# A change to a kernel

A Trainium2 kernel in raw Bass. Each change is traced through the code before it is run; then its result is given, and at the end why.

## The inputs

From the reference program:

~~~python
kernel_name = 'mk_macaron_d2_jaxref_r4_fb6e44'
~~~

The reference program's inputs, by name, type and shape:

~~~text
L0_attn_x: float32 [4, 1024, 256]
L0_attn_W_attn: float32 [768, 256]
L0_attn_W_proj: float32 [256, 256]
L0_ffn_kernel: float32 [256, 256]
L0_ffn_bias: float32 [256]
L0_ffn_a: float32 [256, 16]
L0_ffn_b: float32 [16, 256]
L1_attn_W_qkv: float32 [768, 256]
L1_attn_W_out: float32 [256, 256]
L1_attn_b_out: float32 [256]
L1_ffn_r1_w: float32 [128, 262]
L1_ffn_r1_b: float32 [128]
L1_ffn_r2_w: float32 [32, 128]
L1_ffn_w_up: float32 [32, 1024, 256]
L1_ffn_w_down: float32 [32, 256, 512]
L1_ffn_a_up: float32 [16, 256, 256]
L1_ffn_a_down: float32 [16, 256, 128]
~~~

## The kernel

This version passes the check below. Parts that the changes do not touch are left out, as marked.

~~~python
import itertools
from contextlib import ExitStack
import concourse.bass as bass
from concourse import mybir
ALU = mybir.AluOpType
ACT = mybir.ActivationFunctionType
F32 = mybir.dt.float32
BF16 = mybir.dt.bfloat16
I32 = mybir.dt.int32
AX_X = mybir.AxisListType.X
RMAX = bass.bass_isa.ReduceOp.max
P = 128
BATCH, SEQ, C = 4, 1024, 256
TOKENS = BATCH * SEQ
# ... lines 15 to 17 left out
GROUP = GT * P
# ... lines 19 to 25 left out
    def sb(self, name, shape, dt=F32):
        return self.ctx.enter_context(self.nc.sbuf_tensor(f"{self.name}_{name}", shape, dt))
    def sem(self, name):
        self.sems.append(self.nc.alloc_semaphore(name=f"{self.name}_{name}"))
        return self.sems[-1]
# ... lines 31 to 36 left out
        self.eng, self.sem, self.base, self.n = eng, sem, 0, 0
# ... lines 38 to 47 left out
def setup(nc, s, w_dram, b_dram, a_dram, lora_b_dram, x_dram):
    st = Stage(nc, "setup")
    sb, sem = st.sb, st.sem
# ... lines 51 to 65 left out
    with nc.Block(no_gpsimd_drain=True) as block:
        @block.sync
        def _(sp):
# ... lines 69 to 71 left out
            sp.dma_start(bias_raw[:], b_dram.rearrange("(o c) -> o c", o=1).broadcast_to([P, C])).then_inc(lora_in, 16)
# ... lines 73 to 91 left out
        def _(v):
# ... lines 93 to 97 left out
            nc.vector.tensor_copy(s.identb[:], s.ident[:]).then_inc(ident_bf, 1)
# ... lines 99 to 144 left out
def ffn(nc, s, name):
# ... lines 146 to 148 left out
    sem = st.sem
# ... lines 150 to 152 left out
    with nc.Block(no_gpsimd_drain=True) as block:
        @block.gpsimd
        def _(pool):
            pool.wait_ge(var_made, 1)
            rstd_of(nc, s).then_inc(rstd_made, 1)
            with pool.Fori(0, TURNS) as i:
                for b in range(2):
                    pool.wait_ge(normed, 2 * i + b + 1)
                    xg = s.x[:, bass.ds((2 * i + b) * GT, GT), :]
                    nc.gpsimd.tensor_tensor(xg, xg, s.ffn_bias[:].rearrange("p (o c) -> p o c", o=1)
                                            .broadcast_to([P, GT, C]), ALU.add).then_inc(biased, 1)
# ... lines 164 to 229 left out
def alloc_shared(nc, s):
# ... lines 231 to 238 left out
    s.identb = nc.alloc_sbuf_tensor("ident_bf16", [P, P], BF16)
    s.ffn_w = nc.alloc_sbuf_tensor("ffn_w", [P, CC, C], F32)
    s.ffn_bias = nc.alloc_sbuf_tensor("ffn_bias", [P, C], F32)
    s.ps = nc.alloc_psum_tensor("psum", [P, 8, 512], F32)
HEADS, HD = 16, 16
QUAD = 4
QUADS = HEADS // QUAD
BT = SEQ // P
# ... lines 247 to 253 left out
MROW = len(Q_PARTS) * HD
class Use:
    def __init__(self, bank, n, per):
        self.bank, self.n, self.per = bank, n, per
    def before(self, turn):
        return turn * self.per[self.bank] + self.n + 1
    def after(self, turn):
        return turn * self.per[self.bank] + self.n + 2
class Banks:
    def __init__(self, st):
        self.full = [st.sem(f"bank{b}_full") for b in range(8)]
        self.taken = [st.sem(f"bank{b}_taken") for b in range(8)]
# ... lines 266 to 273 left out
def attention(nc, s, wqkv_dram, wproj_dram, router_drams):
    o = Shared()
    o.st = Stage(nc, "attn")
    sb = o.st.sb
    o.v_aug = sb("v_aug", [P, BATCH * SC * HEADS * (HD + 1) + HD])
    o.tail_l = sb("tail_l", [P, BATCH, BT, HEADS])
    o.mask_ts = sb("mask_ts", [P, 2, P], BF16)
    o.mask_st = sb("mask_st", [P, 2 * P], BF16)
# ... lines 282 to 284 left out
    o.q_parts = nc.dram_tensor("q_parts", (BATCH, NPART, C, SEQ), BF16, kind="Internal").ap()
    o.k_parts = nc.dram_tensor("k_parts", (BATCH, NPART, C, SETS), BF16, kind="Internal").ap()
    o.v_tails = nc.dram_tensor("v_tails", (BATCH, P, BT, C), F32, kind="Internal").ap()
# ... lines 288 to 290 left out
def values_of(o, b, j):
    n = HEADS * (HD + 1)
    at = (b * SC + j) * n
    return o.v_aug[:, at:at + n].rearrange("p (h d) -> p h d", d=HD + 1)
def load_quad(sp, o, n, k_hat, q_hat, landed):
    b, q = n // QUADS, n % QUADS
    rows = slice(q * QUAD * HD, (q + 1) * QUAD * HD)
    for i, part in enumerate(K_PARTS):
        sp.dma_start(k_hat[i * HD:(i + 1) * HD], o.k_parts[b, part, rows].rearrange("(h d) t -> d h t", d=HD)).then_inc(landed, 16)
    for i, part in enumerate(Q_PARTS):
        sp.dma_start(q_hat[i * HD:(i + 1) * HD], o.q_parts[b, part, rows].rearrange("(h d) t -> d h t", d=HD)).then_inc(landed, 16)
def attention_front(nc, s, o, wqkv_dram):
    st = Stage(nc, "attnf")
    sb, sem = st.sb, st.sem
# ... lines 305 to 316 left out
    v_tail = sb("v_tail", [P, BT, C])
    mask_f = prod[:, 0, 0:2 * P]
    row_keep = sb("row_keep", [P, 2])
    head_sum = sb("head_sum", [P, HEADS // CC])
    banks = Banks(st)
    full, taken = banks.full, banks.taken
# ... lines 323 to 331 left out
    for b in range(BATCH):
# ... lines 333 to 335 left out
        if b + 1 < BATCH:
# ... lines 337 to 354 left out
    with nc.Block(no_gpsimd_drain=True) as block:
        @block.sync
        def _(sp):
            banks.start(sp)
            sp.dma_start(w[:], wqkv_dram.rearrange("(k p) f -> p k f", p=P)).then_inc(w_in, 16)
            for b in range(BATCH):
# ... lines 361 to 371 left out
                sp.dma_start(o.v_tails[b], v_tail[:]).then_inc(vt_out, 16)
# ... lines 373 to 375 left out
            for z in range(2):
                sp.wait_ge(q_out[z], 16 * NPART * BATCH // 2)
                sp.wait_ge(k_out[z], 16 * NPART * BATCH // 2)
            sp.wait_ge(vt_out, 16 * BATCH)
            sp.wait_ge(first_in, 16 * (len(K_PARTS) + len(Q_PARTS)))
        @block.gpsimd
        def _(pool):
# ... lines 383 to 386 left out
            for level in range(7):
                n, size, at = 64 >> level, 4 << level, P - (P >> level)
                for half in range(2):
                    v = mask_f[:, half * P + at:half * P + at + n]
                    chain.link(nc.gpsimd.affine_select(out=v, in_=v, compare_op=ALU.is_ge, fill=MASKED,
                                                       base=half * P - size + 1, pattern=[[-size, n]],
                                                       channel_multiplier=1))
            for half in range(2):
                v = mask_f[:, half * P + P - 1:half * P + P]
                nc.gpsimd.affine_select(out=v, in_=v, compare_op=ALU.is_ge, fill=MASKED, base=half * P - 2 * P + 1,
# ... lines 397 to 401 left out
            chain.link(nc.gpsimd.affine_select(out=row_keep[:, 0:1], in_=row_keep[:, 0:1], compare_op=ALU.is_ge,
                                               fill=0.0, base=P - 2, pattern=[[0, 1]], channel_multiplier=-1))
            chain.link(nc.gpsimd.affine_select(out=o.tail_count[:, BT - 1:BT], in_=o.tail_count[:, BT - 1:BT],
                                               compare_op=ALU.is_ge, fill=2.0, base=P - 2, pattern=[[0, 1]],
                                               channel_multiplier=-1))
            chain.link(nc.gpsimd.affine_select(out=head_sum[:], in_=head_sum[:], compare_op=ALU.is_ge, fill=0.0,
                                               base=0, pattern=[[-HD, HEADS // CC]], channel_multiplier=1))
            chain.link(nc.gpsimd.affine_select(out=head_sum[:], in_=head_sum[:], compare_op=ALU.is_ge, fill=0.0,
                                               base=HD - 1, pattern=[[HD, HEADS // CC]], channel_multiplier=-1))
            end = BATCH * SC * HEADS * (HD + 1)
            nc.gpsimd.memset(o.v_aug[:, end:end + HD], 0.0)
            for b in range(BATCH):
                for j in range(SC):
                    ones = nc.gpsimd.tensor_copy(values_of(o, b, j)[:, :, HD:HD + 1],
                                                 row_keep[:, j % 2:j % 2 + 1].rearrange("p (o n) -> p o n", o=1)
                                                 .broadcast_to([P, HEADS, 1]))
            ones.then_inc(const_made, 1)
            pool.wait_ge(const_made, 1)
            for b in range(BATCH):
# ... lines 421 to 434 left out
        def _(v):
# ... lines 436 to 495 left out
            nc.vector.tensor_copy(o.mask_st[:], s.ps[:, 7, 0:2 * P]).then_inc(mask_taken, 1)
            for b in range(BATCH):
                z = b % 2
                if b + 1 < BATCH:
# ... lines 500 to 506 left out
                nc.vector.tensor_copy(o.tail_l[:, b].rearrange("p t h -> p (t h)"),
                                      s.ps[:, u.bank, 0:BT * HEADS]).then_inc(taken[u.bank], 1)
        @block.tensor
        def _(pe):
# ... lines 511 to 526 left out
            def batch(b):
# ... lines 528 to 535 left out
                if b + 1 < BATCH:
# ... lines 537 to 557 left out
                pe.wait_ge(taken[u.bank], u.before(0))
                for k in range(BT):
                    for f in range(CC):
                        at = k * HEADS + f * (HEADS // CC)
                        ins = nc.tensor.matmul(s.ps[:, u.bank, at:at + HEADS // CC], prod[:, f, k * P:(k + 1) * P],
                                               head_sum[:], start=True, stop=True)
                ins.then_inc(full[u.bank], 1)
            pe.wait_ge(w_in, 16)
            turn(0)
            pe.wait_ge(mask_made, 2)
            for half in range(2):
                ins = nc.tensor.transpose(s.ps[:, 7, half * P:(half + 1) * P], mask_f[:, half * P:(half + 1) * P], s.ident[:])
            ins.then_inc(mask_turned, 1)
            pe.wait_ge(mask_taken, 1)
            pe.wait_ge(const_made, 1)
            for b in range(BATCH):
                batch(b)
        @block.scalar
        def _(act):
            def evac(u, out, src, scale=None):
                act.wait_ge(full[u.bank], u.after(0))
                if scale is None:
                    ins = nc.scalar.copy(out, src)
                else:
                    ins = nc.scalar.activation(out, src, ACT.Copy, scale=scale)
                ins.then_inc(taken[u.bank], 1)
            def turned(b):
                if b >= 2:
                    act.wait_ge(sets_made, b - 1)
                    act.wait_ge(tails_made, b - 1)
                for g in range(BG):
                    for c in range(CC):
                        evac(u_T[b, g, c], xnT[:, b % 2, c, g * GROUP:(g + 1) * GROUP], s.ps[:, u_T[b, g, c].bank, :])
            turned(0)
            act.wait_ge(const_made, 1)
            for b in range(BATCH):
                z = b % 2
                if b >= 2:
                    act.wait_ge(q_split, NPART * (b - 1))
                    for g in range(BG):
                        for f in range(CC):
                            act.wait_ge(taken[u_kt[b - 2, g, f].bank], u_kt[b - 2, g, f].after(0))
                for g in range(BG):
                    for f in range(CC):
                        u = u_q[b, g, f]
                        evac(u, qT[:, z, f, g * GROUP:(g + 1) * GROUP], s.ps[:, u.bank, :], HD ** -0.5)
                if b + 1 < BATCH:
                    turned(b + 1)
                if b >= 1:
                    act.wait_ge(vt_out, 16 * b)
                for k in range(BT // 2):
                    u = u_vt[b, k]
                    evac(u, v_tail[:, 2 * k:2 * k + 2, :].rearrange("p k c -> p (k c)"), s.ps[:, u.bank, :])
                if b >= 1:
                    act.wait_ge(k_split, NPART * b)
                for f in range(CC):
                    evac(u_k[b, f], kT[:, f, :], s.ps[:, u_k[b, f].bank, :])
                for j in range(SC):
                    u = u_v[b, j]
                    evac(u, values_of(o, b, j)[:, :, 0:HD], s.ps[:, u.bank, 0:C].rearrange("p (h d) -> p h d", d=HD),
                         row_keep[:, j % 2:j % 2 + 1])
    st.close()
def attention_main(nc, s, o, wproj_dram, router_drams):
    st = Stage(nc, "attnm")
    sb, sem = st.sb, st.sem
    RQ, NPROB = 5, 8
    NQ = BATCH * QUADS
    q_hat = [o.q_first] + [sb(f"q_hat{r}", [P, QUAD, SEQ], BF16) for r in range(1, RQ)]
    k_hat = [o.k_first] + [sb(f"k_hat{r}", [P, QUAD, SETS], BF16) for r in range(1, RQ)]
    v_tail = sb("v_tail", [P, 2, BT, C])
    top = sb("top", [P, 2, BT, HEADS])
    tail_p = sb("tail_p", [P, 2, BT, HEADS])
    m_res = sb("m_res", [P, BT, QUAD])
    m_part = sb("m_part", [P, 2, BT, NPART * QUAD], BF16)
    mT = sb("mT", [NPART * QUAD, 2, SEQ], BF16)
    prob = sb("prob", [P, NPROB, GROUP])
    oT = sb("oT", [P, 2, QUADS, SEQ])
    tail_v = sb("tail_v", [P, 2, C])
    on = sb("on", [P, 2, C])
    onT = sb("onT", [P, 2, CC, P])
# ... lines 638 to 645 stand in the diff
        for b in range(BATCH - 1):
            first = NI * (QUADS * b + QUADS + 2) + 10
            for k in range(BT):
                at[first + 8 * k] = ("O1", b, k, None)
                at[first + 8 * k + 4] = ("O2", b, k, None)
                at[first + 8 * k + 6] = ("O3", b, k, None)
        return at
    def steps():
        at = backs()
        for i in range(NQ + 2):
            a = [("A", i, h, t) for h in range(QUAD) for t in range(len(A_TILES))] if i < NQ else []
            b = [("B", i - 2, h, t) for t in range(len(B_BLOCKS)) for h in range(QUAD)] if i >= 2 else []
            for n in range(NI):
                if n == 6 and 1 <= i <= NQ:
                    yield ("MT", i - 1, None, None)
                    if i % QUADS == 0:
                        yield ("TE", i // QUADS - 1, None, None)
                if n == 10 and 1 <= i <= NQ and i % QUADS == 0:
                    yield ("TW", i // QUADS - 1, None, None)
                if a:
                    yield a[n]
                if b:
                    yield b[n]
                if NI * i + n in at:
                    yield at[NI * i + n]
            if a:
                yield ("M", i, None, None)
    STEPS = list(steps())
    banks = Banks(st)
    full, taken = banks.full, banks.taken
    u_a, u_b, u_o, u_m, u_ot, u_ont, u_out, na, nb = {}, {}, {}, {}, {}, {}, {}, 0, 0
    for kind, q, h, t in STEPS:
        if kind == "A":
            u_a[q, h, t] = banks.use(na % (5 if q < 2 else 2))
            na += 1
        elif kind == "B":
            u_b[q, h, t] = banks.use(2 + nb % 3 if q < NQ - 2 else nb % 5)
            nb += 1
            if h == 0 and t in (0, 2):
                u_o[q, t // 2] = banks.use(5 + t // 2)
        elif kind == "MT":
            u_m[q] = banks.use(7)
        elif kind == "O1":
            u_ot[q, h] = banks.use(7)
        elif kind == "O2":
            u_ont[q, h] = banks.use(7)
        elif kind == "O3":
            u_out[q, h] = banks.use(7)
    LAST = BATCH - 1
    for k in range(BT):
# ... lines 696 to 701 stand in the diff
    m_in = [sem(f"m_in{z}") for z in range(2)]
    vt_in = [sem(f"vt_in{z}") for z in range(2)]
    HAT = 16 * (len(K_PARTS) + len(Q_PARTS))
    with nc.Block(no_gpsimd_drain=True) as block:
        @block.sync
        def _(sp):
            banks.start(sp)
            def load(n):
                r = n % RQ
                if n >= RQ:
                    for h in range(QUAD):
                        u = u_b[n - RQ, h, len(B_BLOCKS) - 1]
                        sp.wait_ge(taken[u.bank], u.after(0))
                load_quad(sp, o, n, k_hat[r], q_hat[r], hat_in[r])
            def maxima(n):
                sp.wait_ge(taken[7], u_m[n].after(0))
                for part in range(NPART):
                    sp.dma_start(q_hat[n % RQ][MROW + part:MROW + part + 1], mT[part * QUAD:(part + 1) * QUAD, n % 2, :]).then_inc(m_in[n % 2], 16)
            def tails(b):
                if b >= 2:
                    sp.wait_ge(tailv_made, BT * (b - 1))
                sp.dma_start(v_tail[:, b % 2], o.v_tails[b]).then_inc(vt_in[b % 2], 16)
            for n in range(1, RQ - 1):
                load(n)
            sp.dma_start(wp[:], wproj_dram.rearrange("(k p) f -> p k f", p=P)).then_inc(wp_in, 16)
            router.load(sp)
            for i in range(1, NQ + 1):
                maxima(i - 1)
                if i % QUADS == 2:
                    tails(i // QUADS)
                if i + RQ - 2 < NQ:
                    load(i + RQ - 2)
        @block.gpsimd
        def _(pool):
# ... lines 736 to 754 stand in the diff
            def highest(n, h, t):
                u, tiles = u_a[n, h, t], A_TILES[t]
                width = (tiles[0] // 2 + 1) * P
                v.wait_ge(full[u.bank], u.after(0))
                hh = n % QUADS * QUAD + h
                nc.vector.tensor_reduce(top[:, n // QUADS % 2, tiles[0]:tiles[-1] + 1, hh:hh + 1],
                                        s.ps[:, u.bank, 0:len(tiles) * width].rearrange("p (t n) -> p t n", n=width),
                                        AX_X, ALU.max).then_inc(taken[u.bank], 1)
            def maxima(n):
                b, q, z = n // QUADS, n % QUADS, n // QUADS % 2
                for t in range(-5, 0):
                    u = u_a[n, QUAD - 1, len(A_TILES) + t]
                    v.wait_ge(taken[u.bank], u.after(0))
                heads = slice(q * QUAD, (q + 1) * QUAD)
                mp = m_part[:, n % 2].rearrange("p t (n h) -> p t n h", n=NPART)
                chain.link(nc.vector.tensor_tensor(top[:, z, :, heads], top[:, z, :, heads], o.tail_l[:, b, :, heads], ALU.max))
                if n >= 2:
                    v.wait_ge(full[7], u_m[n - 2].after(0))
                chain.link(nc.vector.tensor_scalar(mp[:, :, 0], top[:, z, :, heads], -1.0, None, ALU.mult))
                chain.link(nc.vector.scalar_tensor_tensor(out=m_res[:], in0=top[:, z, :, heads], scalar=-1.0,
                                                          in1=mp[:, :, 0], op0=ALU.mult, op1=ALU.subtract))
                chain.link(nc.vector.tensor_copy(mp[:, :, 1], m_res[:]))
                nc.vector.tensor_tensor(mp[:, :, 2], m_res[:], mp[:, :, 1], ALU.subtract).then_inc(m_split, 1)
                if q == QUADS - 1:
                    if b >= 2:
                        v.wait_ge(tailv_made, BT * (b - 1))
                    nc.vector.tensor_tensor(tail_p[:, z], o.tail_l[:, b], top[:, z], ALU.subtract).then_inc(tl_ready, 1)
                v.wait_ge(m_split, n + 1)
            def weigh(b):
                z = b % 2
                v.wait_ge(tail_exp, b + 1)
                nc.vector.tensor_tensor(tail_p[:, z], tail_p[:, z], o.tail_count[:].rearrange("p (t o) -> p t o", o=1)
                                        .broadcast_to([P, BT, HEADS]), ALU.mult).then_inc(weighted, 1)
                v.wait_ge(weighted, b + 1)
            def normal(b, k):
                u = u_ot[b, k]
                by_head = s.ps[:, u.bank, :].rearrange("p (h d) -> p h d", d=32)
                v.wait_ge(full[u.bank], u.after(0))
                chain.link(nc.vector.tensor_tensor(den[:, k % 2], by_head[:, :, HD], tail_p[:, b % 2, k, :], ALU.add))
                v.wait_ge(tailv_made, BT * b + k + 1)
                n = BT * b + k
                if n >= 2:
                    before = u_ont[(n - 2) // BT, (n - 2) % BT]
                    v.wait_ge(full[before.bank], before.after(0))
                nc.vector.tensor_tensor(on[:, k % 2].rearrange("p (h d) -> p h d", d=HD), by_head[:, :, 0:HD],
                                        tail_v[:, k % 2].rearrange("p (h d) -> p h d", d=HD),
                                        ALU.add).then_inc(taken[u.bank], 1)
                chain.link(nc.vector.reciprocal(den[:, k % 2], den[:, k % 2]))
                v.wait_ge(taken[u.bank], u.after(0))
                nc.vector.tensor_tensor(on[:, k % 2].rearrange("p (h d) -> p h d", d=HD),
                                        on[:, k % 2].rearrange("p (h d) -> p h d", d=HD),
                                        den[:, k % 2].rearrange("p (h o) -> p h o", o=1).broadcast_to([P, HEADS, HD]),
                                        ALU.mult).then_inc(on_made, 1)
            def update(b, k):
                u = u_out[b, k]
                v.wait_ge(full[u.bank], u.after(0))
                xk = s.x[:, BT * b + k, :]
                nc.vector.tensor_tensor(xk, xk, s.ps[:, u.bank, 0:C], ALU.add).then_inc(taken[u.bank], 1)
                v.wait_ge(taken[u.bank], u.after(0))
                nc.vector.bn_stats(s.stats[:, BT * b + k, :], xk)
            for kind, n, h, t in STEPS:
                if kind == "A":
                    highest(n, h, t)
                elif kind == "M":
                    maxima(n)
                elif kind == "TW":
                    weigh(n)
                elif kind == "O1":
                    normal(n, h)
                elif kind == "O3":
                    update(n, h)
                    if (n, h) == (0, BT - 1):
                        router.fold_mean(nc, v)
            for k in range(BT):
                normal(LAST, k)
                if k >= 1:
                    update(LAST, k - 1)
            update(LAST, BT - 1)
        @block.tensor
        def _(pe):
            def scores_a(n, h, t):
                u, r = u_a[n, h, t], n % RQ
                pe.wait_ge(taken[u.bank], u.before(0))
                for i, tile in enumerate(A_TILES[t]):
                    width = (tile // 2 + 1) * P
                    out = s.ps[:, u.bank, i * width:(i + 1) * width]
                    nc.tensor.matmul(out[:, width - P:width], s.identb[:], o.mask_ts[:, tile % 2, :], start=(i == 0), stop=False,
                                     skip_group_check=True)
                    ins = nc.tensor.matmul(out, q_hat[r][0:MROW, h, tile * P:(tile + 1) * P], k_hat[r][0:MROW, h, 0:width],
                                           start=False, stop=True, skip_group_check=True)
                ins.then_inc(full[u.bank], 1)
# ... lines 846 to 857 stand in the diff
                if j == 0:
# ... lines 859 to 865 stand in the diff
                                           skip_group_check=True)
                ins.then_inc(full[u.bank] if t in (1, 5) else probs_used, 1)
            def turn_m(n):
                pe.wait_ge(m_split, n + 1)
                pe.wait_ge(taken[7], u_m[n].before(0))
                dst = s.ps[0:NPART * QUAD, 7, :].bitcast(BF16)
                for k in range(BT):
                    ins = nc.tensor.transpose(dst[:, k * P:(k + 1) * P], m_part[:, n % 2, k, :], s.identb[:])
                ins.then_inc(full[7], 1)
            def out_turn(b, k):
                u = u_ot[b, k]
                if k == 0:
                    for g in range(BG):
                        made = u_o[QUADS * b + QUADS - 1, g]
                        pe.wait_ge(taken[made.bank], made.after(0))
                pe.wait_ge(taken[u.bank], u.before(0))
                for q in range(QUADS):
                    ins = nc.tensor.transpose(s.ps[:, u.bank, q * P:(q + 1) * P], oT[:, b % 2, q, k * P:(k + 1) * P], s.ident[:])
                ins.then_inc(full[u.bank], 1)
            def on_turn(b, k):
                u = u_ont[b, k]
                pe.wait_ge(on_made, BT * b + k + 1)
                pe.wait_ge(taken[u.bank], u.before(0))
                for c in range(CC):
                    ins = nc.tensor.transpose(s.ps[:, u.bank, c * P:(c + 1) * P], on[:, k % 2, c * P:(c + 1) * P], s.ident[:])
                ins.then_inc(full[u.bank], 1)
            def project(b, k):
                u = u_out[b, k]
                if (b, k) == (0, 0):
                    pe.wait_ge(wp_in, 16)
                pe.wait_ge(taken[u_ont[b, k].bank], u_ont[b, k].after(0))
                pe.wait_ge(taken[u.bank], u.before(0))
                for c in range(CC):
                    ins = nc.tensor.matmul(s.ps[:, u.bank, 0:C], onT[:, k % 2, c, :], wp[:, c, :], start=(c == 0), stop=(c == CC - 1))
                ins.then_inc(full[u.bank], 1)
            pending = None
            for kind, n, h, t in STEPS:
                if kind == "A":
                    if h == 0 and t == 0 and n > 0:
                        pe.wait_ge(hat_in[n % RQ], HAT * (n // RQ + (n % RQ > 0)))
                    scores_a(n, h, t)
                elif kind == "B":
                    if h == 0 and t == 0:
                        pe.wait_ge(m_in[n % 2], 16 * NPART * (n // 2 + 1))
                        if n == 0:
                            pe.wait_ge(ones_made, 1)
                    scores_b(n, h, t)
                    if h == QUAD - 1:
                        if pending:
                            values(*pending)
                        pending = (n, t)
                elif kind == "MT":
                    turn_m(n)
                elif kind == "O1":
                    out_turn(n, h)
                elif kind == "O2":
                    on_turn(n, h)
                elif kind == "O3":
                    project(n, h)
            values(*pending)
            out_turn(LAST, 0)
            for k in range(BT):
                if k + 1 < BT:
                    out_turn(LAST, k + 1)
                on_turn(LAST, k)
                project(LAST, k)
        @block.scalar
        def _(act):
            def evac(u, out, src):
                act.wait_ge(full[u.bank], u.after(0))
                nc.scalar.copy(out, src).then_inc(taken[u.bank], 1)
            def take_o(n, t):
                if t in (1, 5):
                    g = t // 4
                    b, q = n // QUADS, n % QUADS
                    if b >= 2 and q == 0:
                        for k in range(BT):
                            read = u_ot[b - 2, k]
                            act.wait_ge(full[read.bank], read.after(0))
                    evac(u_o[n, g], oT[:, b % 2, q, g * GROUP:(g + 1) * GROUP], s.ps[:, u_o[n, g].bank, :])
# ... lines 946 to 953 left out
            for kind, n, h, t in STEPS:
                if kind == "B":
# ... lines 956 to 963 left out
                    u, i, at = u_b[n, h, t], B_ORDER[n, h, t], B_BLOCKS[t][2]
                    act.wait_ge(full[u.bank], u.after(0))
                    nc.scalar.activation(prob[:, i % NPROB, at:GROUP], s.ps[:, u.bank, at:GROUP],
# ... lines 967 to 971 left out
                elif kind == "MT":
# ... lines 973 to 975 left out
                elif kind == "TE":
                    act.wait_ge(tl_ready, n + 1)
                    nc.scalar.activation(tail_p[:, n % 2], tail_p[:, n % 2], ACT.Exp).then_inc(tail_exp, 1)
                elif kind == "O2":
                    turned(n, h)
            take_o(*BLOCKS[-1])
            for k in range(BT):
                turned(LAST, k)
# ... lines 984 to 1006 left out
class RouterSetup:
    def __init__(self, st, s, drams):
# ... lines 1009 to 1011 left out
        self.ints = st.sb("ints", [P, EXPERTS + CAP + 2 * TILES + 1 + ST_TILES], I32)
        self.mine = st.sb("mine", [P, P], F32)
    def load(self, sp):
# ... lines 1015 to 1018 left out
        sp.dma_start(mean_w[:], mean_dram.rearrange("(o h) -> o h", o=1).broadcast_to([P, HIDDEN])).then_inc(loaded, 16)
        sp.dma_start(s.r1b[:], r1b_dram.rearrange("(h o) -> h o", o=1)).then_inc(loaded, 16)
        sp.dma_start(s.r2[:], r2_dram).then_inc(loaded, 16)
    def constants(self, nc, pool):
        s, ints, pool_chain = self.s, self.ints, self.pool_chain
        chain = Chain(pool, pool_chain)
        at = 0
# ... lines 1026 to 1036 left out
        chain.link(nc.gpsimd.tensor_copy(s.same_e[:].rearrange("p (j e) -> p j e", e=HALF), self.mine[:, 0:HALF].rearrange(
            "p (o e) -> p o e", o=1).broadcast_to([P, PARTS, HALF])))
# ... lines 1039 to 1061 left out
def alloc_moe(nc, s):
    sb = nc.alloc_sbuf_tensor
# ... lines 1064 to 1081 left out
    s.xn_rows = nc.dram_tensor("xn_rows", (TOKENS, ROW), F32, kind="Internal").ap()
    s.x_sum = nc.dram_tensor("x_sum", (TOKENS + SPARE, C), F32, kind="Internal").ap()
class Moe:
    def __init__(self, nc, s, name, up_dram, down_dram, aup_dram, adown_dram, out=None):
# ... lines 1086 to 1091 left out
        self.prob = st.sb("prob", [P, TILES, EXPERTS])
        self.of_pick = st.sb("of_pick", [P, QUADS_E, ST_TILES, 2])
        self.gather_i = st.sb("gather_i", [P, SLOT_TILES], I32)
        self.scatter_i = st.sb("scatter_i", [P, QUADS_E * 2 * ST_TILES], I32)
# ... lines 1096 to 1110 left out
    def gather(self, pool, quad):
        q = quad % 2
        for i, tiles in enumerate(TWO):
# ... lines 1114 to 1126 left out
class Choice:
# ... lines 1128 to 1130 left out
        def sb(n, shape, dt=F32):
            return st.sb(name + n, shape, dt)
# ... lines 1133 to 1145 left out
        self.tiles = SLOT_TILES // 2
# ... lines 1147 to 1156 left out
        self.bank, self.score_bank = 4, 6 + half
# ... lines 1158 to 1161 left out
    def scores(self, v, key, prob):
        for g in range(PT):
            tiles = slice(g, TILES, PT)
            self.nc.vector.scalar_tensor_tensor(
                out=self.above[:, g * P:(g + 1) * P].rearrange("p (j e) -> p j e", e=HALF), in0=self.of_half(key)[:, tiles],
                scalar=-1.0, in1=self.of_half(prob)[:, tiles], op0=ALU.add, op1=ALU.add).then_inc(self.scored, 1)
    def halves(self, v):
        nc = self.nc
        v.wait_ge(self.score_copied, 1)
        bits = self.score[:].bitcast(I32)
        nc.vector.memset(self.one[:], 1.0)
        nc.vector.tensor_scalar(self.n_above[:].bitcast(I32), bits, 16, None, ALU.arith_shift_right).then_inc(self.halved, 1)
        nc.vector.tensor_scalar(self.n_equal[:].bitcast(I32), bits, 0xFFFF, None, ALU.bitwise_and).then_inc(self.halved, 1)
# ... lines 1175 to 1197 left out
    def decide(self, v, k, split):
# ... lines 1199 to 1205 left out
        nc.vector.scalar_tensor_tensor(out=self.tries[:], in0=self.steps[:].broadcast_to([P, 4]), scalar=float((HIGH + LOW)[k]),
# ... lines 1207 to 1214 left out
    def scan(self, v, i):
# ... lines 1216 to 1220 left out
        ones = self.one[:].broadcast_to([P, COLS])
# ... lines 1222 to 1248 left out
    def lists(self, v):
# ... lines 1250 to 1274 left out
        spare_no = s.spare_no[:].rearrange("p (o k) -> p o k", o=1).broadcast_to([P, 2 * self.quads, ST_TILES])
# ... lines 1276 to 1281 left out
    def lows(self, pool):
        pool.wait_ge(self.halved, 2)
        self.nc.gpsimd.tensor_scalar(self.equal[:], self.n_equal[:].bitcast(I32), 0.5, None, ALU.add).then_inc(self.low_made, 1)
    def values(self, pool):
        nc, s, m = self.nc, self.s, self.m
        for i in range(2):
            mine, out = self.of_half(m.pick[i]), m.value[:, i, self.half]
            nc.gpsimd.tensor_tensor(out[:, :, 0:HALF], mine, s.tile_no[:, i * TILES:(i + 1) * TILES].rearrange(
                "p (t o) -> p t o", o=1).broadcast_to([P, TILES, HALF]), ALU.mult)
# ... lines 1291 to 1295 left out
    def highs(self, act):
        act.wait_ge(self.halved, 2)
        self.nc.scalar.activation(self.score[:], self.n_above[:].bitcast(I32), ACT.Copy, bias=0.5).then_inc(self.high_made, 1)
# ... lines 1299 to 1316 left out
    def total(self, pe, k, split):
        nc, s, totals = self.nc, self.s, self.s.ps[:, self.bank, 0:3]
        pe.wait_ge(self.tried, self.turn_of(k))
        if split:
            nc.tensor.matmul(totals, s.same_e[:], s.may_under[:], start=True, stop=False, skip_group_check=True)
            pe.wait_ge(self.parted, k + 1)
            nc.tensor.matmul(totals[:, 1:2], s.twice_e[:], self.part[:], start=False, stop=False, skip_group_check=True)
        pe.wait_ge(self.counted, k + 1)
        pe.wait_ge(self.signed, k + 1)
        nc.tensor.matmul(totals, s.same_e[:], self.under[:], start=not split, stop=True,
                         skip_group_check=True).then_inc(self.totaled, 1)
# ... lines 1328 to 1338 left out
    def table(self, pe, i, tiles):
        pe.wait_ge(self.pos_made, 2)
        last = 2 * TILES - 1
        for t in tiles:
            n, rows = i * TILES + t, slice(t % 4 * VALUES * HALF, (t % 4 + 1) * VALUES * HALF)
            pe.wait_ge(self.hot_made, n + 1)
            ins = self.nc.tensor.matmul(self.s.ps[rows, self.bank, 0:CAP], self.m.value[:, i, self.half, t], self.m.hot[:, i, t],
                                        start=(n < 4), stop=(n > last - 4), skip_group_check=True)
# ... lines 1347 to 1354 left out
class RouterFront:
# ... lines 1356 to 1358 left out
        sb, sem = st.sb, st.sem
# ... lines 1360 to 1375 left out
        self.full, self.taken = banks.full, banks.taken
# ... lines 1377 to 1467 left out
    def take(self, act, g):
        u = self.u_l[g]
        act.wait_ge(self.full[u.bank], u.after(0))
        self.nc.scalar.copy(self.m.prob[:, g * GT:(g + 1) * GT, :], self.s.ps[:, u.bank, 0:GT * EXPERTS].rearrange(
# ... lines 1472 to 1490 left out
        for before in (self.u_x[g, 0], self.u_x[g, 1], self.u_s[g]):
# ... lines 1492 to 1508 left out
        elif what in ("turn_s", "hidden", "logits"):
            {"turn_s": self.u_s, "hidden": self.u_h, "logits": self.u_l}[what][g] = use()
def ffn_router(nc, s, name, m):
# ... lines 1512 to 1516 left out
    sem = st.sem
# ... lines 1518 to 1520 left out
    full, taken = banks.full, banks.taken
# ... lines 1522 to 1534 left out
    with nc.Block(no_gpsimd_drain=True) as block:
# ... lines 1536 to 1542 left out
        def _(pool):
            def bias(g):
                pool.wait_ge(normed, g + 1)
                xg = s.x[:, GT * g:GT * g + GT, :]
                nc.gpsimd.tensor_tensor(xg, xg, s.ffn_bias[:].rearrange("p (o c) -> p o c", o=1)
                                        .broadcast_to([P, GT, C]), ALU.add).then_inc(biased, 1)
# ... lines 1549 to 1651 left out
def route(nc, s, name, m):
    st = Stage(nc, name)
    sb, sem = st.sb, st.sem
    prob, (pick1, pick2) = m.prob, m.pick
# ... lines 1656 to 1661 left out
    with nc.Block(no_gpsimd_drain=True) as block:
# ... lines 1663 to 1682 left out
        def _(act):
            act.wait_ge(shifted, 1)
            nc.scalar.activation(prob[:], prob[:], ACT.Exp).then_inc(exped, 1)
# ... lines 1686 to 1703 left out
        def _(v):
            chain = Chain(v, dve)
            first.bind(v)
            def per_expert(c):
                return c.rearrange("p (t o) -> p t o", o=1).broadcast_to([P, TILES, EXPERTS])
            top, total, m1, m2, k1 = (col[:, i, :] for i in range(5))
            chain.link(nc.vector.tensor_reduce(top, prob[:], AX_X, ALU.max))
            nc.vector.tensor_tensor(prob[:], prob[:], per_expert(top), ALU.subtract).then_inc(shifted, 1)
            v.wait_ge(exped, 1)
            chain.link(nc.vector.tensor_reduce(total, prob[:], AX_X, ALU.add))
            chain.link(nc.vector.reciprocal(total, total))
            chain.link(nc.vector.tensor_tensor(prob[:], prob[:], per_expert(total), ALU.mult))
            def pick(src, best, out):
                down = s.e_down[:].rearrange("p (o e) -> p o e", o=1).broadcast_to([P, TILES, EXPERTS])
# ... lines 1718 to 1722 left out
            chain.link(pick(prob, m1, pick1))
            chain.link(nc.vector.scalar_tensor_tensor(out=key[:], in0=pick1[:], scalar=-2.0, in1=prob[:], op0=ALU.mult,
# ... lines 1725 to 1728 left out
            chain.link(nc.vector.tensor_tensor(prob[:], prob[:], key[:], ALU.mult))
            first.scores(v, key, prob)
            second.scores(v, key, prob)
# ... lines 1732 to 1754 left out
def experts(nc, s, name, m):
    st = Stage(nc, name)
    sb, sem = st.sb, st.sem
# ... lines 1758 to 1772 left out
    full, taken = banks.full, banks.taken
# ... lines 1774 to 1798 left out
    STEPS = [("halves", None), ("counts", 0)]
    for k in range(ROUNDS):
        STEPS += [("decide", k), ("ties", None) if k + 1 == ROUNDS else ("counts", k + 1)]
    STEPS += [("scan", 0), ("scan", 1), ("ranks", 0), ("ranks", 1), ("position", 0), ("position", 1)]
    STEPS += [("hots", n) for n in range(2 * TILES // HOTS)] + [("table", None), ("lists", None)]
    def with_steps():
        orders, at = [], 0
        for t in range(TURNS // 2):
            order = []
            for what, n, i in ORDER:
                order.append((what, n, i))
                searching = at < len(STEPS) and STEPS[at][0] in ("halves", "decide")
                if what == "up" and i in (0, 3) or what == "down" and not searching:
                    take = 2 if searching or at < len(STEPS) and STEPS[at][0] == "position" else 1
                    order += [("choose",) + step for step in STEPS[at:at + take]]
                    at += take
            orders.append(order)
        assert at >= len(STEPS), (at, len(STEPS))
        return orders
    FIRST = with_steps()
    with nc.Block(no_gpsimd_drain=True) as block:
# ... lines 1820 to 1873 left out
        def _(pe):
            def turn_x(t, q):
                for i, tiles in enumerate(TWO):
# ... lines 1877 to 1879 left out
                    for k, tile in enumerate(tiles):
# ... lines 1881 to 1884 left out
            def turn_y(t, q):
                last = u_down[q * EQ + EQ - 1]
                pe.wait_ge(taken[last.bank], last.after(t))
                for i, tiles in enumerate(TWO):
                    u = u_y[q, i]
                    pe.wait_ge(taken[u.bank], u.before(t))
                    for k, tile in enumerate(tiles):
# ... lines 1892 to 1955 left out
        def _(act):
# ... lines 1957 to 1967 left out
            def copy_x(t, q):
                for i, tiles in enumerate(TWO):
# ... lines 1970 to 1975 left out
            def weigh_y(t, q):
                for i, tiles in enumerate(TWO):
# ... lines 1978 to 1982 left out
                    for j, tile in enumerate(tiles):
# ... lines 1984 to 2010 left out
        def _(v):
            late.bind(v)
            def weights(t, q):
                for i, tiles in enumerate(TWO):
# ... lines 2015 to 2061 left out
def linear_router(nc, s, name, m, wqkv_dram, wout_dram, bout_dram):
    st = Stage(nc, name)
    sb, sem = st.sb, st.sem
# ... lines 2065 to 2080 left out
    full, taken = banks.full, banks.taken
# ... lines 2082 to 2086 left out
    for b in range(BATCH + 1):
        r0, r1 = BG * (b - 1), BG * (b - 1) + 1
        if b < BATCH:
# ... lines 2090 to 2106 left out
            if b == BATCH - 1:
# ... lines 2108 to 2135 left out
    with nc.Block(no_gpsimd_drain=True) as block:
        @block.sync
        def _(sp):
            banks.start(sp)
            for g in range(GROUPS):
                sp.dma_start(s.x[:, GT * g:GT * g + GT, :], x_view[g]).then_inc(x_in[g], 16)
                if g == 1:
                    sp.dma_start(w[:, :, 0:3 * C], wqkv_dram.rearrange("(k p) f -> p k f", p=P)).then_inc(w_in, 16)
                    sp.dma_start(wo, wout_dram.rearrange("(k p) f -> p k f", p=P)).then_inc(w_in, 16)
                    sp.dma_start(bias[:], bout_dram.rearrange("(o c) -> o c", o=1).broadcast_to([P, C])).then_inc(w_in, 16)
# ... lines 2146 to 2149 left out
        def _(pool):
# ... lines 2151 to 2154 left out
            def add_bias(b):
                pool.wait_ge(normed, BG * b + BG)
                xb = s.x[:, b * BT:(b + 1) * BT, :]
                nc.gpsimd.tensor_tensor(xb, xb, bias[:].rearrange("p (o c) -> p o c", o=1)
                                        .broadcast_to([P, BT, C]), ALU.add).then_inc(biased, 1)
# ... lines 2160 to 2164 left out
            for b in range(BATCH + 1):
# ... lines 2166 to 2170 left out
                if b + 1 < BATCH:
                    add_bias(b + 1)
                if b + 2 < BATCH:
                    rstd(b + 2)
        @block.vector
        def _(v):
# ... lines 2177 to 2219 left out
            for b in range(BATCH):
# ... lines 2221 to 2231 left out
                if b + 1 < BATCH:
# ... lines 2233 to 2236 left out
                if b + 1 < BATCH:
# ... lines 2238 to 2240 left out
                for k in range(BT):
# ... lines 2242 to 2247 left out
                    if k == GT and b == BATCH - 1:
# ... lines 2249 to 2251 left out
                if b + 2 < BATCH:
# ... lines 2253 to 2261 left out
        def _(pe):
            def project(u, out, pairs):
                pe.wait_ge(taken[u.bank], u.before(0))
                for c, (lhsT, rhs) in enumerate(pairs):
# ... lines 2266 to 2356 left out
        def _(act):
# ... lines 2358 to 2360 left out
            for b in range(BATCH):
# ... lines 2362 to 2438 left out
def kernel(L0_attn_x, L0_attn_W_attn, L0_attn_W_proj, L0_ffn_kernel, L0_ffn_bias, L0_ffn_a, L0_ffn_b, L1_attn_W_qkv,
# ... lines 2440 to 2463 left out
    for name, a in laid_out.items():
        arrays[f"in_{name}"] = np.ascontiguousarray(a)
        tensors[name] = nc.dram_tensor(f"in_{name}", a.shape, F32, kind="ExternalInput").ap()
    out = nc.dram_tensor("out", (TOKENS + SPARE, C), F32, kind="ExternalOutput").ap()
    macaron(nc, tensors, out)
    r = _run(nc, [arrays], core_ids=[0])
    return r.results[0]["out"][:TOKENS].reshape(BATCH, SEQ, C)
~~~

## The check

Each version is built for the chip and then run in the instruction-level simulator with its race detector on. The run must end, and the outputs must be finite and agree with the reference within bounds. A version can fail by a data race, a semaphore race, a deadlock, NaN or inf, wrong values, a read of memory that it has not written, or a refusal by the build. The simulator fills memory that was never written with NaN and refuses most reads of bytes that still belong to an earlier tile.

## Change 1, to the kernel above

~~~diff
--- before.py
+++ after.py
@@ -638,8 +638,10 @@
     den = sb("den", [P, 2, HEADS])
     router = RouterSetup(st, s, router_drams)
     wp, wp_in = sb("wp", [P, CC, C]), sem("wp_in")
+    keep_st, keep_made = sb("keep_st", [P, 2 * P], I32), sem("keep_made")
     A_TILES = [(0, 1), (2, 3), (4,), (5,), (6,), (7,)]
     B_BLOCKS = [(0, 0, 0), (0, 1, 256), (1, 0, 0), (1, 1, 0), (1, 2, 0), (1, 3, 256)]
+    ON_EDGE = [t for t, (g, j, at) in enumerate(B_BLOCKS) if j >= 2 * g]
     NI = QUAD * len(A_TILES)
     def backs():
         at = {}
@@ -696,6 +698,8 @@
         u_ot[LAST, k], u_ont[LAST, k], u_out[LAST, k] = banks.use(k % 2), banks.use(2 + k % 2), banks.use(4 + k % 2)
     BLOCKS = [(q, t) for kind, q, h, t in STEPS if kind == "B" and h == 0]
     B_ORDER = {(q, h, t): n for n, (q, h, t) in enumerate((q, h, t) for kind, q, h, t in STEPS if kind == "B")}
+    KEPT = {at: n + 1 for n, at in enumerate(at for at in B_ORDER if at[2] in ON_EDGE)}
+    kept = sem("kept")
     dve, probs_used, m_split, tl_ready, tail_exp, weighted, tailv_made, on_made, ones_made = (
         sem(n) for n in ("dve", "probs_used", "m_split", "tl_ready", "tail_exp", "weighted", "tailv_made", "on_made", "ones_made"))
     hat_in = [sem(f"hat_in{r}") for r in range(RQ)]
@@ -736,19 +740,35 @@
             for k in k_hat:
                 ins = nc.gpsimd.memset(k[MROW:MROW + NPART].rearrange("p h t -> p (h t)"), 1.0)
             ins.then_inc(ones_made, 1)
+            nc.gpsimd.tensor_scalar(keep_st[:], o.mask_st[:], 0.0, -1.0, ALU.is_ge, ALU.mult).then_inc(keep_made, 1)
             pool.wait_ge(ones_made, 1)
             router.constants(nc, pool)
-            for b in range(BATCH):
-                for k in range(BT):
-                    if k == 0:
-                        pool.wait_ge(weighted, b + 1)
-                        pool.wait_ge(vt_in[b % 2], 16 * (b // 2 + 1))
-                    if BT * b + k >= 2:
-                        pool.wait_ge(on_made, BT * b + k - 1)
-                    nc.gpsimd.tensor_tensor(tail_v[:, k % 2].rearrange("p (h d) -> p h d", d=HD),
-                                            v_tail[:, b % 2, k].rearrange("p (h d) -> p h d", d=HD),
-                                            tail_p[:, b % 2, k, :].rearrange("p (h o) -> p h o", o=1).broadcast_to([P, HEADS, HD]),
-                                            ALU.mult).then_inc(tailv_made, 1)
+            pool.wait_ge(keep_made, 1)
+            def keep(n, h, t):
+                u, i, at = u_b[n, h, t], B_ORDER[n, h, t], B_BLOCKS[t][2]
+                pool.wait_ge(taken[u.bank], u.after(0))
+                edge = prob[:, i % NPROB, at:at + 2 * P].bitcast(I32)
+                nc.gpsimd.tensor_tensor(edge, edge, keep_st[:], ALU.bitwise_and).then_inc(kept, 1)
+            def weigh_tail(b, k):
+                if k == 0:
+                    pool.wait_ge(weighted, b + 1)
+                    pool.wait_ge(vt_in[b % 2], 16 * (b // 2 + 1))
+                if BT * b + k >= 2:
+                    pool.wait_ge(on_made, BT * b + k - 1)
+                nc.gpsimd.tensor_tensor(tail_v[:, k % 2].rearrange("p (h d) -> p h d", d=HD),
+                                        v_tail[:, b % 2, k].rearrange("p (h d) -> p h d", d=HD),
+                                        tail_p[:, b % 2, k, :].rearrange("p (h o) -> p h o", o=1).broadcast_to([P, HEADS, HD]),
+                                        ALU.mult).then_inc(tailv_made, 1)
+            for kind, n, h, t in STEPS:
+                if kind == "B" and t in ON_EDGE:
+                    keep(n, h, t)
+                elif kind == "TW":
+                    weigh_tail(n, 0)
+                    weigh_tail(n, 1)
+                elif kind == "O3" and h + 2 < BT:
+                    weigh_tail(n, h + 2)
+            for k in range(2, BT):
+                weigh_tail(LAST, k)
         @block.vector
         def _(v):
             chain = Chain(v, dve)
@@ -846,12 +866,9 @@
             def scores_b(n, h, t):
                 u, r, (g, j, at) = u_b[n, h, t], n % RQ, B_BLOCKS[t]
                 pe.wait_ge(taken[u.bank], u.before(0))
-                if j >= 2 * g:
-                    nc.tensor.matmul(s.ps[:, u.bank, at:at + 2 * P], s.identb[:], o.mask_st[:], start=True, stop=False,
-                                     skip_group_check=True)
                 nc.tensor.matmul(s.ps[:, u.bank, at:GROUP], k_hat[r][0:MROW + NPART, h, j * P:(j + 1) * P],
                                  q_hat[r][0:MROW + NPART, h, g * GROUP + at:(g + 1) * GROUP],
-                                 start=(j < 2 * g), stop=True, skip_group_check=True).then_inc(full[u.bank], 1)
+                                 start=True, stop=True, skip_group_check=True).then_inc(full[u.bank], 1)
             def values(n, t):
                 g, j, at = B_BLOCKS[t]
                 u = u_o[n, g]
@@ -859,7 +876,10 @@
                     pe.wait_ge(taken[u.bank], u.before(0))
                 for h in range(QUAD):
                     i = B_ORDER[n, h, t]
-                    pe.wait_ge(taken[u_b[n, h, t].bank], u_b[n, h, t].after(0))
+                    if t in ON_EDGE:
+                        pe.wait_ge(kept, KEPT[n, h, t])
+                    else:
+                        pe.wait_ge(taken[u_b[n, h, t].bank], u_b[n, h, t].after(0))
                     first = ((n // QUADS * SC + j) * HEADS + n % QUADS * QUAD + h) * (HD + 1)
                     ins = nc.tensor.matmul(s.ps[32 * h:32 * h + 32, u.bank, at:GROUP], o.v_aug[:, first:first + 32],
                                            prob[:, i % NPROB, at:GROUP], start=(j == 0), stop=(t in (1, 5)),
~~~

### Trace

1. The hunks, in order.
 - Allocation: `keep_st` [P, 256] I32 (1 KiB per partition), semaphore `keep_made`, list `ON_EDGE`.
 - Tables: `KEPT`, semaphore `kept`.
 - Pool: builds `keep_st`, adds `keep`, and moves the tail products from a free loop into the `STEPS` order (`weigh_tail`).
 - `scores_b`: drops the mask matmul; the score matmul always has `start=True`.
 - `values`: waits on `kept` for edge blocks, and on `taken` otherwise.

2. `ON_EDGE` uses `j >= 2 * g`.
 - t=0 (0,0,0) yes; t=1 (0,1,256) yes; t=2 (1,0,0) no; t=3 (1,1,0) no; t=4 (1,2,0) yes; t=5 (1,3,256) yes. So the list is [0,1,4,5], the blocks that had the mask matmul.
 - `keep` covers `at:at + 2 * P`: 0:256 or 256:512 of a 512-wide slot. These are the removed matmul's columns, and all are in bounds.

3. Is the accumulation in `scores_b` still right? Edge blocks formerly used start on the mask and `start=False` on the scores. One matmul now writes `at:GROUP` with `start=True, stop=True`, and the activation reads only `at:GROUP`. The Trainium skill's PSUM page says the first matmul clears the written bits and overwrites, so a lone matmul leaves no stale sum. Closed.

4. Who writes `mask_st`, and what does `keep_st` hold?
 - The front stage does `nc.vector.tensor_copy(o.mask_st[:], ...)` in an earlier block, whose tensor queue waits on `mask_taken`.
 - The mask is built with `fill=MASKED`; its former use as an addend means a kept place holds 0 and a dropped place a large negative.
 - `is_ge` 0 then times -1.0 gives -1 or 0, stored to I32 as all ones or all zeros.
 - `pool.wait_ge(keep_made, 1)` precedes the first `keep`, so a read by another core is covered too.

5. Does masking after the exponential keep the values? The maximum still comes from `scores_a`, which keeps `mask_ts`. A dropped score can exceed it, giving an exponential above 1. ANDing with zero gives +0.0 whatever the bits, inf included. Kept elements are unchanged. The value matmul, with its ones column for the sum, reads the cleared slot. The result agrees with the former addend.

6. Are counts consistent? `KEPT` enumerates `B_ORDER` in step order, and Pool runs `keep` in step order.
 - First: block (0,0,0) gets 1, and (0,3,1) gets 8.
 - Middle: t=4, h=0 of the first quad gets 9, since t=2 and 3 are skipped.
 - Last: (15,3,5) gets 16*16 = 256.
 - One increment each, by one engine, in the same order as the waits.

7. Is `prob` ordered? The activation writes slot i%8; Pool waits `taken[u.bank]` at `u.after(0)`, the wait `values` formerly used, then rewrites it. PE waits on `kept` before reading. The rewrite of the slot by block i+8 was ordered behind `values`, through `probs_used` or the output bank; `values` now follows `keep`, so the same wait covers Pool. The lines of that wait are left out, but the diff does not touch them. PE reuse of the score bank still waits on `taken`; Pool does not access PSUM.

8. Can the merged Pool order deadlock? NI = 4*6 = 24. TW of b falls at step 24*4(b+1)+10: 106, 202, 298, 394. For b=0, `first` = 24*6+10 = 154, so O1(0,k) is at 154+8k and O3(0,k) at 160+8k.
 - b=0: `weigh_tail(0,0)` and `(0,1)` need no `on_made`. `weigh_tail(0,2)` is at O3(0,0), step 160, needing `on_made` 1 from step 154.
 - `weigh_tail(0,7)` is at O3(0,5), step 200, needing 6 from O1(0,5), step 194. `normal(0,7)` at step 210 wants `tailv_made` 8, so it is supplied.
 - b=1 at step 202: `weigh_tail(1,0)` needs `on_made` 8+0-1 = 7, from O1(0,6), which is yielded at step 202 after TW. `weigh_tail(1,1)` needs 8, from O1(0,7) at step 210. Pool therefore stands ahead of its producer.

9. Does the stall from 202 to 210 close a cycle? Step 202 is n=10 of i=8; step 210 is n=18. Block n has t=n//4.
 - A TW precedes nothing of `keep` for t=0,1 (n=0..7), so those are done. t=4 starts at n=16 and is held.
 - PE emits `values(6,1)` at n=11 (kept available), and `values(6,2)` at n=15 (no `kept`). `values(6,3)` comes at n=19, also without `kept`; `values(6,4)` is later still. So PE reaches `out_turn(0,7)` at n=18 without the held keeps.
 - The activation for n=16..18 reuses slots of n=8..10, t=2, whose `values` ran at n=15. For n=12..15 it reuses t=1 slots, freed at n=11.
 - Vector needs only `tailv_made` 7 and 8, already given; bank 7 advances through O2(0,6) at 206 and O3(0,6) at 208.
 - `on_made` reaches 8 and Pool resumes. The pattern repeats at 298 (first 250) and at 394 (first 346), where B still runs for quad 14.

10. The other ends of the merged order.
 - `tails(2)` waits `tailv_made` 8, given near step 200, before its place at i=10. `tails(3)` waits 16, from O3(1,5) at 296, before i=14. `vt_in` is issued at i=2, 6, 10, 14, ahead of the TWs.
 - After `STEPS`, `weigh_tail(LAST, 2..7)` waits for 25..30; `normal(LAST, 0)` and `(LAST, 1)` use the pair from TW, then each follows. The total is 32, all in order.
 - `tail_v[:, k % 2]` is still guarded by `on_made`.

11. Legality on GpSimd. All `keep` operands are SBUF I32 of [P, 256], with no PSUM. The printed bitwise operations elsewhere run on VectorE. The Trainium skill's GPSIMD page names native 32-bit integer addition and does not say whether a bitwise AND is accepted there. The printed lines settle neither way, so a build refusal remains a risk. The 1 KiB growth is small.

12. Weighing: no fault follows from the printed lines. The riskiest new access is Pool's in-place rewrite of `prob`, closed by `pool.wait_ge(taken[u.bank], u.after(0))` before and `pe.wait_ge(kept, KEPT[n, h, t])` after. The stall at step 202 resolves at 210. The forecast is a pass, with the engine's bitwise operation as the main doubt.

Verdict before the run: it passes the check (chance of passing: 57 in 100).

### Result

The version was refused by the build.

~~~text
AssertionError: tensor_tensor on nc.gpsimd: bitwise_and on dt.int32 tiles has no Pool-engine integer datapath (neuron-cc: NCC_EBIR039 "Integer operation bitwise_and with dtype int32 not supported on Pool engine"); the 32-bit integer ops there are add, subtract, mult, divide and pow; the bit-vector ops and bypass run on nc.vector.tensor_tensor, mod and abs_max on neither engine's tensor_tensor
  line 289, in attention: attention_main(nc, s, o, wproj_dram, router_drams)
  line 738, in attention_main: @block.gpsimd
  line 764, in _: keep(n, h, t)
  line 751, in keep: nc.gpsimd.tensor_tensor(edge, edge, keep_st[:], ALU.bitwise_and).then_inc(kept, 1)
~~~

## Trying a fix

Step 11 named this risk. `keep` gives `nc.gpsimd.tensor_tensor` two int32 tiles with `ALU.bitwise_and`, refused with NCC_EBIR039. The repair must clear or preserve bits with an integer operation Pool has: `mult` by 0 or 1, so `keep_st` must hold 1, not -1, where kept.

~~~diff
--- before.py
+++ after.py
@@ -741,5 +741,5 @@
                 ins = nc.gpsimd.memset(k[MROW:MROW + NPART].rearrange("p h t -> p (h t)"), 1.0)
             ins.then_inc(ones_made, 1)
-            nc.gpsimd.tensor_scalar(keep_st[:], o.mask_st[:], 0.0, -1.0, ALU.is_ge, ALU.mult).then_inc(keep_made, 1)
+            nc.gpsimd.tensor_scalar(keep_st[:], o.mask_st[:], 0.0, 1.0, ALU.is_ge, ALU.mult).then_inc(keep_made, 1)
             pool.wait_ge(ones_made, 1)
             router.constants(nc, pool)
@@ -749,5 +749,5 @@
                 pool.wait_ge(taken[u.bank], u.after(0))
                 edge = prob[:, i % NPROB, at:at + 2 * P].bitcast(I32)
-                nc.gpsimd.tensor_tensor(edge, edge, keep_st[:], ALU.bitwise_and).then_inc(kept, 1)
+                nc.gpsimd.tensor_tensor(edge, edge, keep_st[:], ALU.mult).then_inc(kept, 1)
             def weigh_tail(b, k):
                 if k == 0:
~~~

The message lists `mult` among Pool's int32 operations. A factor of 1 keeps the bit pattern and 0 gives +0.0, even from inf. If the product passed through fp32, rounding would disturb only low mantissa bits. Tiles, counts and waits are unchanged, and the `tensor_scalar` line was already traced without refusal. The remaining risks are a later build check, a hidden fault in the merged Pool order, and the left-out slot waits. Chance of passing: 82 in 100.

The patched version failed with a data race.

~~~text
RaceCondition: Serialization hazard (Pool instruction with Q7 core 0 writing SBUF partitions 96-111 then Pool instruction with Q7 core 6 writing SBUF partitions 96-111): the earlier instruction is Pool instruction #83 and engine Pool is only synchronized with Pool instructions through #78 when the current instruction issues; two Q7 cores both reading, or both writing, the same 16 SBUF partitions at the same time can corrupt data and hang the Pool engine (seen on trn2 hardware). Make the Pool engine wait for the earlier instruction's completion before it issues the current one.
Earlier instruction:
I-2244 :  PL Memset out=[dt.bfloat16@attnm_k_hat4_set+196608:[[2048, 3], [1, 2048]]] mode=Const constant=16256  update:S[attnm_ones_made]++1
Current instruction:
[cut]
~~~

### A second try, on top of the first

The first fault is gone: the build accepts `ALU.mult` on int32. The new race was hidden by that refusal. The message's earlier instruction is the last `k_hat` memset. It starts at partition 96, so core 0 serves 96-111. The current instruction is cut; in code order it is the `keep_st` `tensor_scalar`, which starts at partition 0 and gives 96-111 to core 6. The change put it before `pool.wait_ge(ones_made, 1)`, so Pool is synchronized only through #78 while the memset is #83. Before the change that wait stood directly behind the memsets. The repair must put it there again, ahead of `tensor_scalar`. The `keep_made` wait also moves ahead of `router.constants`, whose left-out instructions may start at other partitions and previously followed a drained Pool.

~~~diff
--- before.py
+++ after.py
@@ -741,8 +741,8 @@
                 ins = nc.gpsimd.memset(k[MROW:MROW + NPART].rearrange("p h t -> p (h t)"), 1.0)
             ins.then_inc(ones_made, 1)
+            pool.wait_ge(ones_made, 1)
             nc.gpsimd.tensor_scalar(keep_st[:], o.mask_st[:], 0.0, 1.0, ALU.is_ge, ALU.mult).then_inc(keep_made, 1)
-            pool.wait_ge(ones_made, 1)
+            pool.wait_ge(keep_made, 1)
             router.constants(nc, pool)
-            pool.wait_ge(keep_made, 1)
             def keep(n, h, t):
                 u, i, at = u_b[n, h, t], B_ORDER[n, h, t], B_BLOCKS[t][2]
~~~

The memset has completed before `tensor_scalar` issues, and `tensor_scalar` before the router constants, so neither pair can put two cores on the same partitions. The waits need only earlier Pool work, so they add no cycle. `keep` and `weigh_tail` both start at partition 0. What remains is a hidden fault later in the merged order: the left-out wait for a `prob` slot, or the last `router.constants` instruction against the first `keep`. Chance of passing: 83 in 100.

The patched version passed the check.

The pass confirms that the build takes the integer `mult` and that the values stay within bounds; it does not show whether Pool's product is exact in every bit, and the patched version was not run on a chip. It cures both faults for the check and keeps masking on Pool. It gives up issuing `tensor_scalar` while the memsets finish. Moving the `keep_made` wait ahead of `router.constants` rests on a guess at left-out lines and was not run alone, so its need is unproven.

## Why change 1 failed

The deciding rule for the refusal comes from the build's message: Pool's 32-bit integer operations do not include the bit-vector ones. Before the change Pool had no such operation on `prob`; the mask was added by a matmul. The assertion fires while the block is being built, so no wait bears on it. An exact integer product with 1 leaves the bits of `edge` unchanged, and one with 0 clears them; keeping -1 would have negated the kept patterns.

The race has another rule. The Trainium skill's GPSIMD page states that consecutive Pool instructions are not a barrier between the Q7 cores. The cores are counted from the operand's start partition, so two instructions with different starts can put two cores on the same 16 partitions, even when they write different tensors. Before the change `pool.wait_ge(ones_made, 1)` stood between the memsets and whatever Pool issued next.

On a chip. The build refuses this version, so no program exists and nothing reaches a chip.

The trace in hindsight. Step 11 found the place of the refusal and left it open: "a build refusal remains a risk". Step 12 then forecast a pass with that as "the main doubt". It was assumed that Pool accepts the operation, although nothing cited supported it.

The printed code leaned the other way. The passing kernel's printed `bitwise_and` and `arith_shift_right`, in `halves`, both run on `nc.vector`, while in `lows` Pool takes the int32 input through `ALU.add`. With only an integer add cited for Pool, a refusal deserved more weight.

The second fault was missed. Step 4 checked that `keep_made` covers the reads of `keep_st`, but no step compared the new `tensor_scalar` with the memsets issued before it. The diff shows it above `pool.wait_ge(ones_made, 1)`, and the memsets start at `MROW`, not at partition 0. So step 12's "no fault follows from the printed lines" was false.

The recounts in steps 6 and 8 to 10 hold: 256 increments of `kept`, steps 202 and 210, and 32 tail products. The patched version keeps that order of `weigh_tail` and `keep`.

To carry over. When a change puts a bitwise operation on int32 tiles on `nc.gpsimd.tensor_tensor`, check the operation against the integer operations Pool has: add, subtract, mult, divide and pow. A 0 or 1 integer multiply can mask values there, as this run shows within the bounds of the check, but a mask of -1 and 0 cannot be carried over to it unchanged. When a Pool instruction is inserted, compare its start partition with those of the Pool instructions not yet waited for, even if they touch other tensors. The hazard arises where two different cores would both read, or both write, the same 16 partitions.
